# A change to a kernel

A Trainium2 kernel in raw Bass. Each change is traced through the code before it is run; then its result is given, and at the end why.

## The kernel

This version passes the check below. Parts that the changes do not touch are left out, as marked.

~~~python
from contextlib import ExitStack
import concourse.bass as bass
from concourse import mybir
F32 = mybir.dt.float32
BF16 = mybir.dt.bfloat16
I32 = mybir.dt.int32
F32R = mybir.dt.float32r
ALU = mybir.AluOpType
ACT = mybir.ActivationFunctionType
AX = mybir.AxisListType.X
P = 128
NODES, D = 3125, 128
# ... lines 13 to 16 left out
NV = NT + NBLK - 1
VB = 5
NB = NV // VB
DEPTH = 3
SB = 4
NS = -(-NV // SB)
# ... lines 23 to 28 left out
HEADS, C = 4, 32
# ... lines 30 to 34 left out
SH, RAD = 18, 22
# ... lines 36 to 70 left out
VPG = P // 8
RG = -(-NV // VPG)
ROWS_RING = 5
GROUPS = ((0, 0, 64), (0, 64, 128), (1, 0, 64), (1, 64, 128), (2, 0, 64), (2, 64, 96), (2, 96, 128), (3, 0, NV - 3 * P))
DSLOT = 64
assert CB * CHUNKS == NBLK
assert GRP * NSRC >= NODES and all((s * 73 + 36) >> 11 == s * SUBW // NSRC for s in range(SUBS))
assert NB * VB == NV and (NB - PEEL) % DEPTH == 0 and AV <= BANKS - 1 and AB * AV < GA * P and SLOTS % 2 == 0 and NVA == NT + SUBS - 1 and SPAN * P <= 4096 and SUBS % PER_BLK == 0 and OBLK == 2 and OVER < P
def gnn_program(nc, x, edge_ids, last_dst, edge_attrs, species, w1a, w1b, b1, w2, row_params, wlr, wup,
                wr1, wr2, wdn_a, wdn_b, wsk, out):
    ctx = ExitStack()
    with ctx:
        def sb(name, shape, dt=F32):
            return ctx.enter_context(nc.sbuf_tensor(name, shape, dt))
        def sem(name):
            return ctx.enter_context(nc.semaphore(name))
        def dram(name, shape, dt=F32):
            return nc.dram_tensor(name, shape, dt).ap()
        tables = [dram(f"table{i}", [NPAD, D]) for i in range(2)]
        adjacency = dram("adjacency", [SBLK, P, ABLK])
# ... lines 91 to 97 stand in the diff
        SIZES = {}
        def place(name, shape, dt=F32):
            SIZES[name] = (sum(SIZES[n][1] for n in SIZES), -(-(shape[1] * shape[2] * shape[3] if len(shape) == 4 else shape[1] * shape[2] if len(shape) == 3 else shape[1]) // 8) * 8)
            return sb(name, shape, dt)
        ALL_W = 44208
        with nc.sbuf_tensor("ALL_R", [P, ALL_W], F32R) as ALL_R:
            pass
        HB = place("HB", [P, NBLK * HW])
        H = HB[:, 0:NBLK * D].rearrange("p (b d) -> p b d", b=NBLK)
        HT_AT = NV * 8 + NPAD + 136
        RX = place("RX", [P, HT_AT + 2 * NV * HEADS + 80])
        HT = (RX, HT_AT)
        with nc.sbuf_tensor("HOT_R", [P, 2 * VB * NSRC], F32R) as HOT_R:
            pass
        SCR = place("SCR", [P, 7688])
        AT = place("AT", [P, ROWS, NV + 1])
# ... lines 114 to 117 left out
        G = place("G", [P, DEPTH, VB, D])
# ... lines 119 to 122 left out
        low_sums = sb("low_sums", [P, 2, HW])
        sum_words = low_sums[0:1, 0, 0:NS].bitcast(I32)
        node_of_row = sb("node_of_row", [P, OBLK, NBLK])
        jumps = sb("jumps", [P, OVER])
        src_idx = sb("src_idx", [P, NV + 1], I32)
        block_words = sb("block_words", [1, NB], I32)
        ident = sb("ident", [P, P])
        ident_b = sb("ident_b", [P, P], BF16)
        iota_i = sb("iota_i", [P, P], I32)
        iota = sb("iota", [P, P])
        iota_h = sb("iota_h", [P, NSRC + P], mybir.dt.int16)
        zeros_b = sb("zeros_b", [P, KEYS], BF16)
        stv = sb("stv", [P, 8, GA])
        stvi = sb("stvi", [P, GA], I32)
        bv = sb("bv", [P, GA])
        small = sb("small", [P, 8, NBLK])
        inv_deg = sb("inv_deg", [P, 2, NBLK])
        no_edges = sb("no_edges", [P, NBLK])
        self_score = sb("self_score", [P, NBLK, HEADS])
        node_max = sb("node_max", [P, NBLK, HEADS])
        self_prob = sb("self_prob", [P, NBLK, HEADS])
        means = sb("means", [P, NBLK, 32])
        tv = sb("tv", [P, 6, VG])
        tvi = sb("tvi", [P, VG], I32)
        vrow = sb("vrow", [4, P], I32)
        rowi = begins[0:1, 0:2 * NT + 600].bitcast(I32)
        rowf = begins[0:1, 2 * NT + 600:4 * NT + 600]
        ones_row = sb("ones_row", [1, P])
        w1a_s, w2_s, wup_s = (sb(n, [P, D]) for n in ("w1a_s", "w2_s", "wup_s"))
        w1b_s = sb("w1b_s", [32, D])
        b1_s = sb("b1_s", [P, 1])
# ... lines 154 to 160 stand in the diff
        def view(t, offset, dims, parts=P, dt=None):
            t, at = t if isinstance(t, tuple) else (t, 0)
            width = 1
            for n in t.shape[1:]:
                width *= n
            return bass.AP(t, offset + at, [[width, parts]] + [list(d) for d in dims])
        def adj(slot):
            return lambda c, m: exact((RX, slot * ABLK + c * m), [[1, m]])
        def first_adj(b):
            at = b % RING * P if b < NBLK else (RING + b - NBLK) * P
            return lambda c, m: exact((RX, c * WIDE + at), [[1, m]])
        H0 = view(HB, 0, [[HW, NBLK], [1, HW]])
        HIGH0_AT = 2 * VB * NSRC
        PART1_AT = SH * (NV + 1)
        IN_AT = (ROWS * (NV + 1) - PART1_AT) // D - NBLK
        assert HIGH0_AT + NPAD <= 7680 and (NBLK - IN_AT) * D + OBLK * 2 * HW <= 4 * NT + 600
# ... lines 177 to 186 left out
        def exact(at, dims, parts=P):
            tensor, offset = at
            name = [n for n, u in (("HB", HB), ("RX", RX), ("SCR", SCR), ("AT", AT), ("EI", EI), ("G", G), ("begins", begins)) if u is tensor][0]
            return bass.AP(ALL_R, SIZES[name][0] + offset, [[ALL_W, parts]] + [list(d) for d in dims])
        def both(p, c, w):
            first, second = (high(p, c), low(p, c)) if p else (low(p, c), high(p, c))
            gap = exact(second, [[1, 1]]).offset - exact(first, [[1, 1]]).offset
            return exact(first, [[gap, 2], [1, w]])
        def part(at):
            return exact(at, [[1, D]]).bitcast(F32)
# ... lines 197 to 205 left out
        assert 2 * NT + 602 + AB * BANK_W <= 4 * NT + 600 and (HOTS - 16) * KEYS // 2 <= 2 * NT + 602 and BANK_W % 4 == 0
        WIDE = (RING * PER_BLK + OVER) * SUBW
        KEY_AT = 22 * (NV + 1)
        assert NBLK * WIDE <= SIZES["RX"][1] + NPAD + 1280 and ROWS * (NV + 1) - KEY_AT >= 16 * KEYS // 2
        assert all((m * 171 >> 12) == m // (RING * PER_BLK) for m in range(SUBS))
        def wide(at, n):
            return exact((RX, 0), [[WIDE, NBLK], [1, 64 * SUBW]])[:, :, bass.ds(at, n)]
# ... lines 213 to 215 left out
        def key_rows(g):
            return view(G, g * 2 * P, [[1, 2 * P]])
# ... lines 218 to 220 left out
        def src_hot(v):
            return view(G, v % HOTS * P // 2, [[1, P // 2]]).bitcast(BF16)
# ... lines 223 to 246 left out
        assert sum(BATCH_OF, []) == list(range(NB))
# ... lines 248 to 258 left out
        assert 2 * NSRC + LA <= 1280
# ... lines 260 to 274 left out
        def fill_copy(f):
# ... lines 276 to 280 left out
            else:
                w = min(P, NV + 1 - g * P)
                row = (0, 4, 8, 12, SH)[j - 2]
# ... lines 284 to 294 left out
        assert GROUPED_AT <= DEPTH * VB * (D + P) - 4 * VB * LA
        def grouped(p, j):
            return GROUPED_R[:, (2 * p + j) * VB * LA:(2 * p + j + 1) * VB * LA]
        def OHD(p):
            return view(G, OHD_AT + p * VB * P // 2, [[1, VB * P // 2]]).bitcast(BF16).rearrange("p (v n) -> p v n", v=VB)
        def attr_parts(p):
            return view(G, PARTS3_AT + p * VB * 24, [[1, VB * 24]]).bitcast(BF16).rearrange("p (v n) -> p v n", v=VB)
        Z_AT = 0
        ROWS_AT = 2 * VB * D
        RADIAL_AT = ROWS_AT + (ROWS_RING - DEPTH) * VB * D
        NEAR_AT = 5888
        assert RADIAL_AT + RG * P <= 7680 and NEAR_AT + DEPTH * VB * P // 2 <= SH * (NV + 1)
        def score_rows(i):
            return view(G, i * VB * D, [[D, SB], [1, D]]) if i < DEPTH else view(SCR, ROWS_AT + (i - DEPTH) * VB * D, [[D, SB], [1, D]])
# ... lines 309 to 314 stand in the diff
        BACK = 6
        assert RB_AT + BACK * SB * D <= ROWS * (NV + 1)
        LAST_AT = 6848
        LASTM_AT = LAST_AT + P
        KEEP_AT = LASTM_AT + HEADS * len(GROUPS)
        DIF_AT, ARG_AT, FACTOR_AT = KEEP_AT + 8, KEEP_AT + 12, KEEP_AT + 16
        CARRY_AT = 7200
        assert FACTOR_AT + HEADS <= CARRY_AT and CARRY_AT + 2 * P <= SH * (NV + 1)
        PRE_AT, SUF_AT, SIDE_AT, STATIC_AT = 512, 1024, 1536, 1792
        ROW_W = NV + 1
        assert STATIC_AT + 3 * ROW_W <= NBLK * HW
        SCAN_AT = RADIAL_AT + RG * P
        assert SCAN_AT + 4 * ROW_W <= 7688
        DENS, Z_PS = NPAD, 7 * 512
        assert DENS + 8 * NBLK <= Z_PS
        STARTS = [g * P + p0 for g, p0, _ in GROUPS]
        SIZE = [min(SB, NV - SB * j) for j in range(NS)]
        GROUP_OF = [max(i for i in range(len(GROUPS)) if STARTS[i] <= SB * j) for j in range(NS)]
        FIRST_SUM = [GROUP_OF.index(i) for i in range(len(GROUPS))]
        RATED = [-(-(g * P + p1) // SB) for g, p0, p1 in GROUPS]
        assert all(v % SB == 0 for v in STARTS)
        SUM_STEPS = []
        for j, i in enumerate(GROUP_OF):
            k = RATED[i] + 6
            if j:
                here = SUM_STEPS[-1]
                full = SUM_STEPS.count(here) >= (3 if here >= NS else 2 if here % 4 == 3 else 1)
# ... lines 342 to 344 left out
        assert all(SUM_STEPS[FIRST_SUM[i]] < RATED[i + 1] + 5 for i in range(len(GROUPS) - 1))
        sums_at = lambda k: [j for j in range(NS) if SUM_STEPS[j] == k]
        group_at = lambda k, d: [i for i in range(len(GROUPS)) if RATED[i] + 1 + d == k]
        def rows_of(t, first, n, offset, dims):
# ... lines 349 to 352 left out
            return bass.AP(t, first * width + offset + at, [[width, n]] + [list(d) for d in dims])
        def back_rows(j):
            return AT, RB_AT + j % BACK * SB * D
        PAD = 96
        assert 2 * SB * PAD <= NBLK * 32 and DENS + 8 * (NBLK - 1) + PAD <= Z_PS
        def padded(j):
            return means, j % 2 * SB * PAD
        def OHS(j):
            return view(AT, SPECIES_AT + NPAD + SPECIES * OUTW + j % DEPTH * SB * P, [[P, SB], [1, P]])
# ... lines 362 to 368 left out
        U_AT = T_AT + 3 * VB * C
        CH_AT = U_AT + VB * C
        W_AT = CH_AT + DEPTH * P
# ... lines 372 to 374 left out
        assert HM_AT + 2 * SPECIES * 2 * P <= SH * (NV + 1)
        SKIP_STEP = 3
        assert SKIP_STEP * (NBLK + 1) < NB - DEPTH
        KEPT = 20
        def skip_sum(b):
            return view(AT, (SH + 4) * (NV + 1) + b * OUTW, [[1, OUTW]]) if b < KEPT else view(HB, (b - KEPT) * OUTW, [[1, OUTW]])
        assert KEPT * OUTW <= (ROWS - SH - 4) * (NV + 1)
        def bc(ap_tensor, offset, dims, parts=P):
            return view(ap_tensor, offset, dims, parts)
        S = {}
        def s(name):
            if name not in S:
                S[name] = sem(name)
            return S[name]
        block = ctx.enter_context(nc.Block())
        def batches(eng, body):
            for k in range(NB):
                body(k, k % DEPTH, k // DEPTH)
        uses = lambda p: (NB - 1 - p) // DEPTH + 1
        def before(p, m):
            return (p - 1, m) if p else (DEPTH - 1, m - 1)
        def late(k, n):
            return not (isinstance(k, int) and k < n)
        def written(n):
# ... lines 399 to 408 stand in the diff
        passes = ["score", "conv"]
        @block.sync
        def _(sp):
            sp.dma_start(rowi[:, 0:NT], last_dst).then_inc(s("last_loaded"), 16)
            sp.wait_ge(s("constants_made"), 1)
            sp.dma_start(X[:, 0:NBLK - 1, :], x[0:(NBLK - 1) * P, :].rearrange("(b p) d -> p b d", p=P)).then_inc(s("x_loaded"), 16)
            sp.dma_start(X[0:NODES - (NBLK - 1) * P, NBLK - 1, :], x[(NBLK - 1) * P:NODES, :]).then_inc(s("x_loaded"), 16)
            sp.wait_ge(s("blocks_turned"), 1)
            sp.dma_start(block_of_visit, vrow[:, 0:P]).then_inc(s("blocks_out"), 16)
            sp.wait_ge(s("blocks_out"), 16)
            sp.dma_start(rowi[:, 2 * NT:2 * NT + VW], block_of_visit.rearrange("g v -> (g v)").rearrange("(o n) -> o n", o=1)).then_inc(s("blocks_in"), 16)
            def store_radial_rows(g):
# ... lines 421 to 431 left out
            sp.dma_start(vector_rows, view(AT, (SH + 1) * (NV + 1), [[1, 3 * (NV + 1)]])).then_inc(s("vectors_moved"), 16)
# ... lines 433 to 442 left out
            for n, (i, b, slot, fetch, last) in enumerate(STEPS):
                if n == 2 * SBLK + RING + 1:
                    sp.wait_ge(s("block_updated"), 2 * NBLK)
                    sp.dma_start(view(AT, (SH + 1) * (NV + 1), [[1, 3 * (NV + 1)]]), vector_rows).then_inc(s("vectors_moved"), 16)
                if fetch:
                    sp.wait_ge(s("block_summed"), last + 1)
                    m = NBLK * ROWS_OF[b]
                    sp.dma_start(exact((RX, slot * ABLK), [[1, m]]).bitcast(F32), adjacency[b][:, 0:m]).then_inc(s(f"block_moved{slot}"), 16)
            SP_HIDDEN = RG // 2 + DEPTH + 2
            def load_rows(j):
                v, w = SB * j, SIZE[j] * D
                sp.wait_ge(s(f"rows_stored{j % ROWS_RING}"), 16 * (j // ROWS_RING + 1))
                if j >= BACK:
                    sp.wait_ge(s("sum_done"), j - BACK + 1)
# ... lines 457 to 460 left out
            for i in range(2):
# ... lines 462 to 466 left out
                if i == 0:
# ... lines 468 to 470 left out
                    sp.dma_start(radial, radial_rows.rearrange("v (a e) -> (v a) e", e=P)[0:RG * P, :].rearrange("(g p) e -> p g e", p=P)).then_inc(s("radial_loaded"), 16)
                    sp.wait_ge(s("radial_zeroed"), 1)
                    for j in range(VPG):
                        sp.dma_start(wr1_s[8 * j:8 * j + 8, 8 * j:8 * j + 8], wr1.rearrange("(a q) c -> a q c", q=VB)[:, 0, 0:8]).then_inc(s("radial_loaded"), 16)
                    for k in range(NS + DEPTH):
                        if k < NS:
                            if k >= DEPTH:
                                sp.wait_ge(s("z_hot"), k - DEPTH + 1)
                            w = SIZE[k] * P
                            sp.dma_start(near(k % DEPTH)[:, 0:w], dst_in_block[k * SB * P:k * SB * P + w].partition_broadcast(P)).then_inc(s(f"near_in{k % DEPTH}"), 16)
                        if k >= DEPTH:
                            n = k - DEPTH
                            slot, w = n % ROWS_RING, SIZE[n] * D
                            sp.wait_ge(s(f"score_gathered{slot}"), 16 * SB * (n // ROWS_RING) + 16 * SIZE[n])
# ... lines 485 to 505 stand in the diff
                sp.wait_ge(s("result_ready"), piece_no + 1)
                sp.dma_start(out[b0 * P:b1 * P, :].rearrange("(b p) d -> p b d", p=P), X[:, b0:b1, :]).then_inc(s("out_written"), 16)
            sp.dma_start(out[(NBLK - 1) * P:NODES, :], X[0:NODES - (NBLK - 1) * P, NBLK - 1, :]).then_inc(s("out_written"), 16)
            sp.wait_ge(s("out_written"), 16 * (len(END_PARTS) + 1))
            sp.wait_ge(s("table_written"), written(2))
        @block.gpsimd
        def _(pool):
            pool.memset(X[:, NBLK - 1, :], 0.0).then_inc(s("constants_made"), 1)
            pool.iota(iota_i[:], pattern=[[1, P]], base=0, channel_multiplier=0).then_inc(s("constants_made"), 1)
            pool.iota(tvi[:], pattern=[[P, VG]], base=0, channel_multiplier=1).then_inc(s("constants_made"), 1)
            pool.iota(stvi[:], pattern=[[P, GA]], base=0, channel_multiplier=1).then_inc(s("constants_made"), 1)
            pool.iota(rowi[:, NT:2 * NT], pattern=[[1, NT]], base=0, channel_multiplier=0).then_inc(s("constants_made"), 1)
# ... lines 518 to 527 left out
            for g in range(GA):
                at = bass.IndirectOffsetOnAxis(ap=stvi[:, g:g + 1], axis=0)
                pool.indirect_dma_start(built_ids(g), None, edge_ids, at).then_inc(s("built_ids_in"), 16)
            pool.wait_ge(s("tiles_found"), 1)
            for g in range(VG):
                at = bass.IndirectOffsetOnAxis(ap=tvi[:, g:g + 1], axis=0)
                pool.indirect_dma_start(id_rows(g), None, edge_ids, at).then_inc(s("ids_in"), 16)
            for g in range(VG):
                at = bass.IndirectOffsetOnAxis(ap=tvi[:, g:g + 1], axis=0)
# ... lines 537 to 539 left out
                pool.indirect_dma_start(view(SCR, (g % 2) * N_ATTR * P, [[1, N_ATTR * P]]), None, edge_attrs, at).then_inc(s(f"attrs_in{g % 2}"), 16)
            pool.memset(wr1_s[:], 0.0).then_inc(s("radial_zeroed"), 1)
            pool.wait_ge(s("idx_made"), 1)
            pool.wait_ge(s("table_written"), written(1))
            for k in range(NS):
                i, m = k % ROWS_RING, k // ROWS_RING
                if k >= ROWS_RING:
                    pool.wait_ge(s("z_read"), k - ROWS_RING + 1)
                    pool.wait_ge(s(f"rows_stored{i}"), 16 * m)
                for q in range(SIZE[k]):
                    v = SB * k + q
                    pool.indirect_dma_start(score_rows(i)[:, q], None, tables[0],
# ... lines 552 to 557 stand in the diff
                    if late(k, DEPTH):
                        pool.wait_ge(s("messages_ready"), k - DEPTH + 1)
                    for q in range(VB):
                        pool.indirect_dma_start(G[:, p, q, :], None, tables[i],
                                                bass.IndirectOffsetOnAxis(ap=src_idx[:, VB * k + q:VB * k + q + 1], axis=0)
                                                ).then_inc(s(f"{name}_gathered{p}"), 16)
                batches(pool, gather)
        @block.scalar
        def _(act):
            load_all(act)
            def deviation(n):
                act.wait_ge(s("var_ready"), n + 1)
                act.activation(small[:, 4, :], small[:, 3, :], ACT.Sqrt).then_inc(s("std_ready"), 1)
            def norm_part(n):
# ... lines 572 to 575 left out
                for b in range(4 * ACT_GROUPS):
                    ins = act.activation(to[:, b, :], X[:, b, :], ACT.Relu, bias=small[:, 2, b:b + 1], scale=small[:, 5, b:b + 1])
                    if b % 4 == 3:
                        ins.then_inc(s("normed_act"), 1)
            def copy_fills(first, last):
                for f in range(first, last):
                    act.wait_ge(s("fill_turned"), f + 1)
                    dst, src = fill_copy(f)
                    act.copy(dst, src).then_inc(s("fill_copied_act"), 1)
            act.wait_ge(s("constants_made"), 11)
            copy_fills(0, KINDS_AT)
            for g in range(GA):
                w = min(P, NVA + 1 - g * P)
                act.wait_ge(s("keys_turned"), g + 1)
                act.copy(KS[:, :, g * P:g * P + w], PS[:, key_bank(g), 0:2 * P].rearrange("p (j v) -> p j v", j=2)[:, :, 0:w]).then_inc(s("keys_copied"), 1)
# ... lines 591 to 595 left out
            for j in range(BANKS // 2):
                act.copy(banks(j), zeros2).then_inc(s("banks_zeroed"), 2)
            norm_part(0)
            def copy_means(g):
                w = min(4, NBLK - 4 * g) * P
                act.wait_ge(s("means_turned"), g + 1)
                act.copy(view(SCR, g * 512, [[1, w]], 32), PS[0:32, 4 + g % 2, 0:w]).then_inc(s("mt_ready"), 1)
            def copy_picked(g):
                act.wait_ge(s("mt_ready"), 7 + g)
                act.wait_ge(s("src_means_picked"), g + 2)
                act.copy(view(SCR, g * NSRC, [[1, NSRC]], 16), PS[0:16, 6 + g % 2, 0:NSRC]).then_inc(s("mt_ready"), 1)
            def dst_hot(k):
# ... lines 608 to 610 left out
                act.copy(attr_parts(p)[:, :, 0:16], view(AT, VB * k, [[1, VB], [NV + 1, 16]]))
                for q in range(VB):
                    ins = act.activation(OHD(p)[:, q], iota[:], ACT.Abs, bias=view(EI, 3 * VW + VB * k + q, [[1, 1]]), scale=-1.0)
                ins = act.activation(hot_src(p, VB - 1), iota_h[:, 0:NSRC], ACT.Abs, bias=view(EI, 2 * VW + VB * k + VB - 1, [[1, 1]]), scale=-1.0)
                ins.then_inc(s("dst_hot"), 1)
                act.wait_ge(s("dst_hot"), 2 * k + 1)
                act.activation(hot_src(p, VB - 1), hot_src(p, VB - 1), ACT.Relu, bias=1.0, scale=-1.0)
                act.activation(OHD(p), OHD(p), ACT.Relu, bias=1.0, scale=-1.0).then_inc(s("dst_hot"), 1)
            def copy_low(n):
# ... lines 620 to 624 left out
                act.copy(low_sums[0:ROWS_OF[b], n % 2, 0:w], PS[0:ROWS_OF[b], n % 2, 0:w]).then_inc(s("low_copied"), 1)
            def select_over(n):
# ... lines 627 to 630 left out
                for j in range(OBLK):
                    tile = view(sel_tile(OBLK * u + j), 0, [[1, P]])
                    act.activation(tile, iota[:], ACT.Abs, bias=node_of_row[:, j, b:b + 1], scale=-1.0).then_inc(s("sel_made"), 1)
                    act.wait_ge(s("sel_made"), 2 * (OBLK * u + j) + 1)
                    act.activation(exact(sel_tile(OBLK * u + j), [[1, P]]), tile, ACT.Relu, bias=1.0, scale=-1.0).then_inc(s("sel_made"), 1)
            act.wait_ge(s("near_stored"), 16 * VG)
            for j in range(SLOTS // 2):
# ... lines 638 to 642 left out
                for q in range(2):
                    to = wide(((word >> (10 + 6 * q)) & 63) << 4, SUBW)
                    ins = act.copy(to, view(PS, (2 * j + q) % BANKS * 512, [[SUBW, NBLK], [1, SUBW]]))
                ins.then_inc(s("pair_copied"), 1)
                if j < (SLOTS - BANKS) // 2:
                    act.wait_ge(s("pair_copied"), j + 1)
                    act.copy(banks(j), zeros2).then_inc(s("banks_zeroed"), 2)
# ... lines 650 to 668 left out
            act.wait_ge(s("weights_loaded"), W_ALL)
# ... lines 670 to 674 left out
            def sum_one_hot(j):
                v, n = SB * j, SIZE[j]
                if j >= DEPTH:
                    act.wait_ge(s("sum_done"), j - DEPTH + 1)
                hot = OHS(j)
                for q in range(n):
                    ins = act.activation(hot[:, q], iota[:], ACT.Abs, bias=view(EI, 3 * VW + v + q, [[1, 1]]), scale=-1.0)
                ins.then_inc(s("sum_distance"), 1)
                i = GROUP_OF[j]
                act.wait_ge(s("probs_ready"), i + 1)
                act.wait_ge(s("maxima_placed"), 2 * i + 1)
                if j >= 2:
                    act.wait_ge(s("sum_done"), j - 1)
                act.copy(view(*padded(j), [[PAD, n], [HEADS, 2], [1, HEADS]]), view(HT, v * HEADS, [[HEADS, n], [MS_AT, 2], [1, HEADS]]))
                act.wait_ge(s("sum_distance"), j + 1)
                hot = hot.rearrange("p a b -> p (a b)")[:, 0:n * P]
                act.activation(hot, hot, ACT.Relu, bias=1.0, scale=-1.0).then_inc(s("sum_hot"), 1)
            act.wait_ge(s("sum_words_made"), 1)
# ... lines 693 to 698 stand in the diff
                    if i:
                        act.wait_ge(s("maxima_placed"), 2 * i)
                        act.activation(view(AT, FACTOR_AT, [[1, HEADS]]), view(AT, ARG_AT, [[1, HEADS]]), ACT.Exp).then_inc(s("factor_ready"), 1)
                for j in sums_at(k):
                    sum_one_hot(j)
                for i in group_at(k, 3):
                    g, p0, p1 = GROUPS[i]
                    probs = view(HT, STARTS[i] * HEADS, [[1, (p1 - p0) * HEADS]])
                    act.wait_ge(s("below_max"), 2 * i + 2)
                    act.activation(probs, probs, ACT.Exp).then_inc(s("probs_ready"), 1)
            act.wait_ge(s("self_below_max"), 1)
            act.activation(self_exp, self_exp, ACT.Exp).then_inc(s("self_prob_ready"), 1)
            for half, (b0, b1) in enumerate(HALVES):
                act.wait_ge(s("elu_arg"), half + 1)
                act.activation(XR[:, b0:b1, :], H[:, b0:b1, :], ACT.Relu, scale=-1.0).then_inc(s("elu_exp"), 1)
                act.wait_ge(s("elu_exp"), 2 * half + 1)
                act.activation(XR[:, b0:b1, :], XR[:, b0:b1, :], ACT.Exp, scale=-1.0).then_inc(s("elu_exp"), 1)
            norm_part(3)
            for g in range(1, 7, 2):
                act.wait_ge(s("up_made"), g + 1)
                act.activation(view(RX, XL_AT + g * 512, [[1, 4 * P]]), PS[:, g, :], ACT.Copy, scale=32.0 ** -0.5).then_inc(s("up_copied_act"), 1)
            def conv(k, p, m):
                if late(k, 1):
# ... lines 722 to 728 stand in the diff
                    ins = act.activation(OH[:, p, q, :], iota[:], ACT.Abs, bias=view(EI, 3 * VW + VB * k + q, [[1, 1]]), scale=-1.0)
                ins.then_inc(s("conv_distance"), 1)
                b = k // SKIP_STEP - 1
                if k % SKIP_STEP == 1 and 0 <= b < NBLK:
                    act.wait_ge(s("skip_made"), b + 1)
                    act.activation(skip_sum(b), PS[:, 7, 0:OUTW], ACT.Copy, scale=0.5 * 32.0 ** -0.5).then_inc(s("skip_copied"), 1)
                act.wait_ge(s("conv_distance"), k + 1)
                oh = OH[:, p].rearrange("p a b -> p (a b)")
                act.activation(oh, oh, ACT.Relu, bias=1.0, scale=-1.0).then_inc(s("conv_hot"), 1)
            batches(act, conv)
            weights_and_hot(NB - 1, LAST[0])
            def gate_part(piece_no):
# ... lines 741 to 743 left out
                act.activation(gates, gates, ACT.Silu).then_inc(s("gates_ready"), 1)
            for b in range(NBLK):
# ... lines 746 to 748 left out
                act.activation(view(SCR, AC_AT + (b % 4) * 256, [[1, 256]]), PS[:, b % 4, 0:256], ACT.Copy, scale=SUM_SCALE).then_inc(s("final_copied"), 1)
# ... lines 750 to 754 left out
        def _(dve):
# ... lines 756 to 768 left out
            def norm(n):
# ... lines 770 to 782 left out
                for b in range(4 * ACT_GROUPS, NBLK):
                    ins = dve.tensor_scalar(to[:, b, :], X[:, b, :], mean_var[:, b, 0:1], small[:, 5, b:b + 1], ALU.subtract, ALU.mult)
# ... lines 785 to 820 left out
            done(dve.tensor_tensor(stv[:, 2, 0:2], bv[:, 0:2], stv[:, 1, 0:2], ALU.subtract))
# ... lines 822 to 826 left out
            done(dve.tensor_tensor(stv[:, 3, 0:2], stv[:, 1, 0:2], turn, ALU.subtract))
# ... lines 828 to 838 left out
            done(dve.tensor_tensor(stv[:, 3, :], bv[:], stv[:, 0, :], ALU.subtract))
# ... lines 840 to 853 left out
            done(dve.tensor_tensor(tv[:, 3, :], tv[:, 0, :], tv[:, 2, :], ALU.subtract))
# ... lines 855 to 872 left out
            done(dve.tensor_tensor(in_order, jumps[0:1], iota[0:1, 1:1 + OVER], ALU.subtract))
# ... lines 874 to 880 left out
            keys_of = lambda i: view(G, i * P, [[2 * P, GA], [1, P]])
# ... lines 882 to 921 left out
            dve.tensor_scalar(invalid_neg[:], vb, 1.0, BIG, ALU.subtract, ALU.mult)
# ... lines 923 to 945 left out
            done(dve.tensor_tensor(over_sub, jumps[:], iota[:, 1:1 + OVER], ALU.subtract))
# ... lines 947 to 954 left out
            high0, low0 = exact((SCR, HIGH0_AT), [[D, NBLK], [1, D]]), exact((HB, 0), [[HW, NBLK], [1, D]])
            dve.memset(exact((SCR, HIGH0_AT + NBLK * D), [[1, 2]]).bitcast(F32), 0.0)
            dve.memset(exact((HB, D), [[HW, NBLK], [1, HW - D]]).bitcast(F32), 1.0)
            for j in range(OBLK):
                dve.memset(exact(over_sums(j), [[1, 2 * HW]]).bitcast(F32), 0.0)
            dve.tensor_copy(high0, H0[:, :, 0:D])
            done(dve.tensor_tensor(X[:], X[:], H0[:, :, 0:D], ALU.add))
            done(dve.tensor_tensor(low0, H0[:, :, 0:D], high0.bitcast(F32), ALU.subtract))
# ... lines 963 to 967 left out
            def attr_batch(k):
# ... lines 969 to 972 left out
                member = view(G, GROUP_AT, [[GRP, VB], [1, GRP], [0, SA]])
                part16 = lambda j: attr_parts(p)[:, :, j * 16:(j + 1) * 16]
                left = view(G, LEFT_AT, [[16, VB], [1, 16]])
                half = lambda at: view(G, at, [[SA, VB], [1, SA]])
                by_group = lambda at: view(G, at, [[SA, VB], [0, GRP], [1, SA]])
# ... lines 978 to 980 left out
                dve.tensor_tensor(view(G, GROUP_AT, [[GRP, VB], [1, GRP]]), view(iota, 0, [[0, VB], [1, GRP]]),
# ... lines 982 to 986 left out
                split = mark(dve.tensor_tensor(half(LOW_AT), attrs(SA), half(HIGH_AT), ALU.subtract))
                dve.tensor_tensor(into(0), member, by_group(HIGH_AT), ALU.mult)
                dve.wait_ge(s("dst_hot"), 2 * k + 1)
                left_made = mark(dve.tensor_tensor(left, attrs(16), part16(0), ALU.subtract))
# ... lines 991 to 995 left out
                left_made = mark(dve.tensor_tensor(left, left, part16(1), ALU.subtract))
# ... lines 997 to 1000 left out
            def split_sums(n):
# ... lines 1002 to 1007 left out
                if i == 0:
                    dve.tensor_copy(exact((tensor, at + D), [[1, HW - D]], m), lower[:, D:HW])
                dve.tensor_tensor(scratch[0:m], PS[0:m, n % 2, w:w + D], lower[:, 0:D], ALU.add).then_inc(s("sums_split"), 1)
                dve.wait_ge(s("sums_split"), n + 1)
                done(dve.tensor_copy(exact((tensor, at), [[1, D]], m), scratch[0:m]))
                dve.tensor_tensor(exact((tensor, at + w), [[1, D]], m), scratch[0:m], exact((tensor, at), [[1, D]], m).bitcast(F32),
                                  ALU.subtract).then_inc(s("over_split"), 1)
                dve.wait_ge(s("over_split"), OBLK * i + b - NBLK + 1)
            def update_node(n):
# ... lines 1017 to 1031 left out
                if i < LAYERS - 1:
                    split = mark(dve.tensor_copy(exact(high(1 - p, b), [[1, D]]), scratch))
                added = dve.scalar_tensor_tensor(X[:, b, :], scratch, 1.0 / (1.0 + i), X[:, b, :], ALU.mult, ALU.add)
                if i < LAYERS - 1:
                    added = mark(added)
                    dve.wait_ge(s("dve_step"), split)
                    dve.tensor_tensor(exact(low(1 - p, b), [[1, D]]), scratch, part(high(1 - p, b)), ALU.subtract).then_inc(s("block_updated"), 1)
# ... lines 1039 to 1077 left out
            dve.wait_ge(s("weights_loaded"), W_ALL)
            row = lambda i: rows_s[:, i * D:(i + 1) * D]
            dve.tensor_tensor(row(3), row(3), row(2), ALU.add)
            dve.tensor_tensor(row(4), row(4), row(2), ALU.subtract)
# ... lines 1082 to 1126 left out
            def rate(k):
                z = lambda j, dims: view(SCR, Z_AT + j % 2 * VB * D, dims)
                if k < NS:
                    i, n = k % ROWS_RING, SIZE[k]
                    dve.wait_ge(s(f"score_gathered{i}"), 16 * SB * (k // ROWS_RING) + 16 * n)
# ... lines 1132 to 1135 left out
                if 1 <= k <= NS:
# ... lines 1137 to 1143 left out
                if k < NS:
# ... lines 1145 to 1147 left out
                if 1 <= k <= NS:
                    dve.wait_ge(s("dve_step"), weighted)
                    dve.tensor_reduce(view(HT, SB * HEADS * (k - 1), [[1, n1 * HEADS]]), z(k - 1, [[C, n1 * HEADS], [1, C]]), AX, ALU.add).then_inc(s("scored"), 1)
# ... lines 1151 to 1158 left out
            def join_ends():
# ... lines 1160 to 1171 left out
                for b in range(1, len(GROUPS)):
                    keep = view(AT, KEEP_AT + b, [[1, 1]])
                    dve.scalar_tensor_tensor(keep, PS[:, 3, STARTS[b]:STARTS[b] + 1], 1.0, keep, ALU.subtract, ALU.mult)
# ... lines 1175 to 1179 left out
            def pack_words():
                dve.wait_ge(s("blocks_in"), 32)
                at = SPECIES_AT + NPAD + SPECIES * OUTW
                word = sum_words[0:1, 0:NS]
                shifted = view(AT, at + VW, [[1, NS]], 1).bitcast(I32)
                block = lambda q: view(AT, at + q, [[SB, NS]], 1).bitcast(I32)
                done(dve.tensor_copy(word, block(0)))
                for q in range(1, SB):
# ... lines 1188 to 1236 left out
            def below_maxima(i):
# ... lines 1238 to 1244 left out
                done(dve.tensor_tensor(e, e, m, ALU.subtract))
                dve.tensor_scalar(e, e, 0.0, None, ALU.min).then_inc(s("below_max"), 1)
            def place_maxima(i):
                g, p0, p1 = GROUPS[i]
                n, v0 = p1 - p0, STARTS[i]
                if i:
# ... lines 1251 to 1253 left out
                    dve.tensor_tensor(dif, view(PS, Z_PS + 12, [[1, HEADS]]), dif, ALU.subtract).then_inc(s("turned_read"), 1)
# ... lines 1255 to 1260 left out
            def rescale(i):
                v = STARTS[i] - 1
                word = dve.value_load(sum_words[0:1, v // SB:v // SB + 1])
                block = (word >> (5 * (v % SB))) & 31
# ... lines 1265 to 1267 left out
                dve.wait_ge(s("sum_done"), FIRST_SUM[i])
                acc = PSF[:, bass.ds(at, D)].rearrange("p (h c) -> p h c", h=HEADS)
                dve.tensor_tensor(acc, acc, view(AT, FACTOR_AT, [[1, HEADS], [0, C]]), ALU.mult)
                both = PSF[:, bass.ds(dens, 8)]
                dve.tensor_tensor(both[:, 0:HEADS], both[:, 0:HEADS], view(AT, FACTOR_AT, [[1, HEADS]]), ALU.mult)
                dve.tensor_tensor(both[:, HEADS:8], both[:, HEADS:8], view(AT, ARG_AT, [[1, HEADS]]), ALU.subtract).then_inc(s("rescaled"), 1)
            def weigh(j):
                i, v, n = GROUP_OF[j], SB * j, SIZE[j]
# ... lines 1276 to 1278 left out
                dve.tensor_tensor(rows, rows, view(HT, v * HEADS, [[HEADS, n], [1, HEADS], [0, C]]), ALU.mult).then_inc(s("weighed"), 1)
            done(dve.memset(view(means, 0, [[1, 2 * SB * PAD]]), 0.0))
            pack_words()
            list_ends()
            for k in range(DEPTH):
                hot_by_dst(k)
            join_ends()
            dve.memset(PS[:, 0:5, :], 0.0)
            dve.memset(PS[:, 6, :], 0.0)
            for k in range(N_STEPS):
                rate(k)
                if k + DEPTH < NS:
# ... lines 1291 to 1298 stand in the diff
                        rescale(GROUP_OF[j])
                    weigh(j)
            sums8 = view(PS, DENS, [[8, NBLK], [1, 8]])
            old, own = (view(SCR, j * HEADS * NBLK, [[HEADS, NBLK], [1, HEADS]]) for j in range(2))
            done(dve.tensor_tensor(old, self_score[:], view(no_edges, 0, [[1, NBLK], [0, HEADS]]), ALU.mult))
            dve.wait_ge(s("sum_done"), NS)
            done(dve.tensor_tensor(old, old, sums8[:, :, 4:8], ALU.add))
            done(dve.tensor_tensor(node_max[:], self_score[:], old, ALU.max))
            dve.tensor_tensor(own, self_score[:], node_max[:], ALU.subtract)
            dve.tensor_tensor(old, old, node_max[:], ALU.subtract).then_inc(s("self_below_max"), 1)
            dve.wait_ge(s("self_prob_ready"), 1)
            done(dve.tensor_tensor(node_max[:], old, sums8[:, :, 0:4], ALU.mult))
# ... lines 1311 to 1348 left out
            dve.wait_ge(s("species_ready"), 1)
# ... lines 1350 to 1353 left out
            def where_to_add(k):
                word = dve.value_load(block_words[0:1, bass.ds(k, 1)])
# ... lines 1356 to 1366 left out
            def message(k, p, m):
                g0 = p * VB * D
                m0 = M_AT + p * VB * MSG
                w0 = W_AT + p * VB * P
                y = lambda dims: view(AT, (SH + 1) * (NV + 1) + VB * k, dims)
# ... lines 1372 to 1377 left out
                dve.wait_ge(s("conv_weights"), k + 1)
                dve.tensor_tensor(view(SCR, T_AT, [[96, VB], [C, 3], [1, C]]), view(G, g0 + C, [[D, VB], [C, 3], [1, C]]),
                                  y([[1, VB], [NV + 1, 3], [0, C]]), ALU.mult)
                dve.tensor_tensor(view(SCR, C_AT, [[C, VB], [1, C]]), view(G, g0, [[D, VB], [1, C]]), view(SCR, w0 + 64, [[P, VB], [1, C]]), ALU.mult).then_inc(s("conv_parts"), 1)
                dve.tensor_tensor(view(SCR, m0, [[MSG, VB], [1, C]]), view(G, g0, [[D, VB], [1, C]]), view(SCR, w0, [[P, VB], [1, C]]), ALU.mult)
# ... lines 1383 to 1389 left out
                dve.tensor_tensor(view(SCR, m0 + 64, [[MSG, VB], [64, 3], [1, C]]), view(G, g0 + C, [[D, VB], [C, 3], [1, C]]),
# ... lines 1391 to 1425 left out
        def _(pe):
# ... lines 1427 to 1485 left out
            for k in range(AB):
# ... lines 1487 to 1489 left out
                for q in range(min(AV, NVA - AV * k)):
                    v = AV * k + q
                    pe.wait_ge(s("visit_hot"), v + 1)
                    pe.matmul(PSF[:, bass.ds(words[q], KEYS)], src_hot(v), key_hot(v), start=False, stop=False,
                              skip_group_check=True).then_inc(s("visit_built"), 1)
            def attr_sums(k):
# ... lines 1496 to 1503 left out
                for q in range(VB):
                    b = (word >> (5 * q)) & 31
                    ins = pe.matmul(PSF[:, bass.ds(b * DSLOT + 4 * 512, 48)], OHD(p)[:, q], attr_parts(p)[:, q],
# ... lines 1507 to 1524 left out
            for n, (i, b, slot, fetch, last) in enumerate(STEPS):
# ... lines 1526 to 1537 left out
                if node:
# ... lines 1539 to 1541 left out
                    for j in range(OBLK):
                        ins = pe.matmul(PS[:, n % 2, 0:2 * w], exact(sel_tile(OBLK * u + j), [[1, P]]), exact(over_sums(j), [[1, 2 * w]]),
# ... lines 1544 to 1560 left out
            pe.wait_ge(s("weights_loaded"), W_ALL)
# ... lines 1562 to 1600 left out
            def turned(k):
# ... lines 1602 to 1613 left out
                if k < RG // 2:
                    if k == 0:
                        pe.wait_ge(s("radial_loaded"), 16 * (1 + VPG))
                    else:
                        pe.wait_ge(s("radial_hidden_ready"), k)
                    pe.matmul(PS[:, 5, 0:256], wr1_s[:], view(SCR, RADIAL_AT + k * 256, [[1, 256]]), start=True, stop=True).then_inc(s("hidden_pre_made"), 1)
            def weighted_sums(j):
                i, v, n = GROUP_OF[j], SB * j, SIZE[j]
# ... lines 1622 to 1630 left out
                for q in range(n):
                    b = (word >> (5 * q)) & 31
                    pe.matmul(PSF[:, bass.ds(b * P, P)], OHS(j)[:, q], view(AT, back_rows(j)[1] + q * D, [[1, D]]), start=False, stop=False, skip_group_check=True)
                    ins = pe.matmul(PSF[:, bass.ds(b * 8 + DENS, PAD)], OHS(j)[:, q], view(padded(j)[0], padded(j)[1] + q * PAD, [[1, PAD]]),
                                    start=False, stop=False, skip_group_check=True)
                ins.then_inc(s("sum_done"), 1)
            def turn_scores(i, k):
# ... lines 1638 to 1640 left out
                pe.wait_ge(s("z_read"), min(k + 1, NS))
# ... lines 1642 to 1644 left out
            def turn_ends(i, k):
                pe.wait_ge(s("to_turn"), 3 * i + 1)
                pe.wait_ge(s("z_read"), min(k + 1, NS))
# ... lines 1648 to 1650 left out
            def turn_carries(i, k):
                pe.wait_ge(s("to_turn"), 3 * i + 2)
                pe.wait_ge(s("z_read"), min(k + 1, NS))
# ... lines 1654 to 1656 left out
            def turn_maxima(i, k):
# ... lines 1658 to 1660 left out
                pe.wait_ge(s("z_read"), min(k + 1, NS))
# ... lines 1662 to 1664 left out
            def spread_shift(i, k):
# ... lines 1666 to 1668 left out
                pe.wait_ge(s("z_read"), min(k + 1, NS))
# ... lines 1670 to 1677 left out
            for k in range(N_STEPS + 1):
                for d, turn in enumerate((turn_scores, turn_ends, turn_carries, turn_maxima, spread_shift)):
                    for i in group_at(k, d):
                        turn(i, k)
                if k + 1 < NS:
                    turned(k + 1)
                for j in sums_at(k - 1):
                    weighted_sums(j)
            turn_h(2)
            for b in range(NBLK):
                if b % 4 == 0:
                    pe.wait_ge(s("ht_ready"), 14 + b // 4 + 1)
                ins = pe.matmul(PS[:, b // 4, (b % 4) * P:(b % 4 + 1) * P], HTF[:, b * P:(b + 1) * P], wup_s[:], start=True, stop=True)
                if b % 4 == 3 or b == NBLK - 1:
# ... lines 1692 to 1704 stand in the diff
                b = k // SKIP_STEP - 1
                if k % SKIP_STEP == 0 and 0 <= b < NBLK:
                    skip(b)
            def skip(b):
                if b:
                    pe.wait_ge(s("skip_copied"), b)
                pe.wait_ge(s("by_species"), b // 2 + 1)
                for kind in range(SPECIES):
                    ins = pe.matmul(PS[:, 7, 0:OUTW], view(AT, HM_AT + (b // 2 % 2 * SPECIES + kind) * 2 * P + b % 2 * P, [[1, P]]),
                                    view(AT, SKIP_AT + kind * OUTW, [[1, OUTW]]), start=kind == 0, stop=kind == SPECIES - 1)
                ins.then_inc(s("skip_made"), 1)
            def sums(k, p):
# ... lines 1717 to 1726 left out
            def update(b):
# ... lines 1728 to 1732 left out
                pe.matmul(ps[:, 0:96], sums_t(0), wdna_s[:], start=True, stop=False, skip_group_check=True)
                ins = pe.matmul(ps[:, 96:160], sums_t(1), wdnb_s[:], start=True, stop=True, skip_group_check=True)
# ... lines 1735 to 1746 left out
def kernel(x, src, dst, edge_attr_16, edge_attr_4, edge_attr_8, node_type_4, L1_gnn_W1, L1_gnn_b1, L1_gnn_W2, L1_gnn_b2,
# ... lines 1748 to 1770 left out
    wr2 = np.zeros((VB, 8, VB, P), f32)
    for q in range(VB):
        wr1[:, q, q, :] = a(L3_gnn_W_r1)
        wr2[q, :, q, :] = a(L3_gnn_W_r2)
# ... lines 1775 to 1777 left out
    arrays = {
# ... lines 1779 to 1786 left out
        "wup": up, "wr1": wr1.reshape(8 * VB, 8 * VB), "wr2": wr2.reshape(8 * VB, VB, P), "wdn_a": dn_a, "wdn_b": dn_b,
# ... lines 1788 to 1795 left out
~~~

## The check

Each version is built for the chip and then run in the instruction-level simulator with its race detector on. The run must end, and the outputs must be finite and agree with the reference within bounds. A version can fail by a data race, a semaphore race, a deadlock, NaN or inf, wrong values, a read of memory that it has not written, or a refusal by the build. The simulator fills memory that was never written with NaN and refuses most reads of bytes that still belong to an earlier tile. The race detector takes semaphore waits and drains, with what follows from them, as order. Queue order serves between TensorE's matmuls and transposes, except in the row-tile case below; on another engine it does not order a compute instruction's write after an earlier compute instruction's read, whatever the distance. It also counts as data races, when nothing orders them, two engines on one PSUM bank and 32-partition quadrant, reads included; two matmuls from different row tiles of one tiling mode into one bank and quadrant; and two Pool instructions in which different Q7 cores both read or both write the same 16 partitions, the cores being counted from each operand's start partition. A wait on an engine's compute instruction covers its earlier compute instructions. Most reads of SBUF or PSUM bytes last written under another tensor's name are refused, padding included.

## Change 1, to the kernel above

~~~diff
--- before.py
+++ after.py
@@ -91,7 +91,7 @@
         vector_rows = dram("vector_rows", [P, 3 * (NV + 1)])
         gathered_rows = dram("gathered_rows", [P, NV * D])
         radial_rows = dram("radial_rows", [VG * P, 8 * P])
-        radial_hidden = dram("radial_hidden", [VPG * RG * 8, P])
+        hidden_parts = [dram(f"hidden_part{i}", [VPG * RG * 8, P]) for i in range(2)]
         dst_in_block = dram("dst_in_block", [VG * P * P], mybir.dt.int16)
         block_of_visit = dram("block_of_visit", [VG, P], I32)
         X = sb("X", [P, NBLK, D])
@@ -154,7 +154,7 @@
         rows_s = sb("rows_s", [P, 5 * D])
         wlr_s = sb("wlr_s", [P, 2 * D])
         wr1_s = sb("wr1_s", [P, P])
-        wr2_s = sb("wr2_s", [8 * VB, VB, P])
+        wr2_s = sb("wr2_s", [2 * 8 * VB, VB, P])
         wdna_s, wdnb_s = sb("wdna_s", [P, 96]), sb("wdnb_s", [P, 64])
         PS = ctx.enter_context(nc.psum_tensor("PS", [P, 8, 512], F32))
         PSF = PS[:, :, :].rearrange("p a b -> p (a b)")
@@ -309,6 +309,12 @@
         def near(i):
             return view(AT, NEAR_AT + i * VB * P // 2, [[1, SB * P // 2]]).bitcast(mybir.dt.int16)
         radial = view(SCR, RADIAL_AT, [[P, RG], [1, P]])
+        def high_piece(c):
+            return exact((G, SB * D + c % DEPTH * 2 * VB * D), [[VB * D, 2], [1, P]])
+        high_stores = lambda i: len(range(i, RG // 2, DEPTH))
+        R2_AT = NEAR_AT
+        r2_part = lambda i: exact((AT, R2_AT + i * VB * P), [[1, VB * P]], 2 * 8 * VB)
+        assert R2_AT + 2 * VB * P <= SH * (NV + 1) and RG % 2 == 0
         END_AT = 2 * NV * HEADS
         SPECIES_AT = 0
         RB_AT = (SH + 4) * (NV + 1)
@@ -399,10 +405,11 @@
             return 16 * CHUNKS * n
         def load_all(eng):
             for t, a in ((w1a_s, w1a), (w1b_s, w1b), (b1_s, b1), (w2_s, w2), (wlr_s, wlr), (wup_s, wup),
-                         (wr2_s, wr2), (wdna_s, wdn_a), (wdnb_s, wdn_b)):
+                         (wr2_s[0:8 * VB], wr2), (wdna_s, wdn_a), (wdnb_s, wdn_b)):
                 eng.dma_start(t[:], a).then_inc(s("weights_loaded"), 16)
+            eng.dma_start(wr2_s[8 * VB:2 * 8 * VB], wr2).then_inc(s("weights_loaded"), 16)
             eng.dma_start(rows_s[:], row_params.partition_broadcast(P)).then_inc(s("weights_loaded"), 16)
-        W_ALL = 10 * 16
+        W_ALL = 11 * 16
         HALVES = ((0, 13), (13, NBLK))
         END_PARTS = ((0, 8), (8, 15), (15, 20), (20, NBLK))
         turn_bank = lambda n, g: g if n else (0, 1, 7)[g % 3]
@@ -485,21 +492,28 @@
                             sp.dma_start(gathered_rows[:, n * SB * D:n * SB * D + w], score_rows(slot).rearrange("p a b -> p (a b)")[:, 0:w]).then_inc(s(f"rows_stored{slot}"), 16)
                             for j in sums_at(n + 2):
                                 load_rows(j)
+                        c = k - DEPTH - 2
+                        if 0 <= c < RG // 2:
+                            sp.wait_ge(s("radial_hidden_ready"), c + 1)
+                            sp.dma_start(hidden_parts[0].rearrange("(g p) e -> p g e", p=P)[:, 2 * c:2 * c + 2], high_piece(c).bitcast(F32)).then_inc(s(f"hidden_moved{c % DEPTH}"), 16)
                         if k == SP_HIDDEN:
-                            sp.wait_ge(s("radial_hidden_ready"), RG // 2)
-                            sp.dma_start(radial_hidden.rearrange("(g p) e -> p g e", p=P), radial).then_inc(s("hidden_stored"), 16)
+                            sp.wait_ge(s("hidden_split"), RG // 2)
+                            sp.dma_start(hidden_parts[1].rearrange("(g p) e -> p g e", p=P), exact((SCR, RADIAL_AT), [[P, RG], [1, P]]).bitcast(F32)).then_inc(s("hidden_stored"), 16)
                     for k in range(NS + 2, N_STEPS):
                         for j in sums_at(k):
                             load_rows(j)
                     for i in range(ROWS_RING):
                         sp.wait_ge(s(f"rows_stored{i}"), 16 * len(range(i, NS, ROWS_RING)))
                     sp.wait_ge(s("hidden_stored"), 16)
+                    for i in range(DEPTH):
+                        sp.wait_ge(s(f"hidden_moved{i}"), 16 * high_stores(i))
                 if i == 1:
                     def load_hidden(k, p, m):
                         if late(k, DEPTH):
                             sp.wait_ge(s("conv_weights_made"), k - DEPTH + 1)
-                        sp.dma_start(bc(SCR, CH_AT + p * P, [[1, P]], 8 * VB),
-                                     radial_hidden[bass.ds(k * 8 * VB, 8 * VB), :]).then_inc(s(f"hidden_back{p}"), 16)
+                        for i in range(2):
+                            sp.dma_start(exact((SCR, CH_AT + p * P), [[1, P]], 2 * 8 * VB)[i * 8 * VB:(i + 1) * 8 * VB].bitcast(F32),
+                                         hidden_parts[i][k * 8 * VB:(k + 1) * 8 * VB, :]).then_inc(s(f"hidden_moved{p}"), 16)
                     batches(sp, load_hidden)
             for piece_no, (b0, b1) in enumerate(END_PARTS):
                 b1 = min(b1, NBLK - 1)
@@ -552,6 +566,11 @@
                                             bass.IndirectOffsetOnAxis(ap=src_idx[:, v:v + 1], axis=0)).then_inc(s(f"score_gathered{i}"), 16)
             pool.wait_ge(s("species_loaded"), 32)
             pool.tensor_copy(view(AT, SPECIES_AT, [[1, NPAD]]), view(AT, SPECIES_AT, [[1, NPAD]]).bitcast(I32)).then_inc(s("species_ready"), 1)
+            pool.wait_ge(s("weights_loaded"), W_ALL)
+            pool.wait_ge(s("sum_done"), NS)
+            pool.tensor_copy(r2_part(0), view(wr2_s, 0, [[1, VB * P]], 2 * 8 * VB)).then_inc(s("species_ready"), 1)
+            pool.wait_ge(s("species_ready"), 2)
+            pool.tensor_tensor(r2_part(1), view(wr2_s, 0, [[1, VB * P]], 2 * 8 * VB), r2_part(0).bitcast(F32), ALU.subtract).then_inc(s("species_ready"), 1)
             for i, name in ((1, "conv"),):
                 pool.wait_ge(s("table_written"), written(i + 1))
                 def gather(k, p, m):
@@ -693,6 +712,10 @@
             for k in range(N_STEPS):
                 if 1 <= k <= RG // 2:
                     act.wait_ge(s("hidden_pre_made"), k)
+                    if k > DEPTH:
+                        act.wait_ge(s(f"hidden_moved{(k - 1) % DEPTH}"), 16 * ((k - 1) // DEPTH))
+                        act.wait_ge(s("hidden_split"), k - DEPTH)
+                    act.activation(high_piece(k - 1), view(PS, 5 * 512, [[P, 2], [1, P]]), ACT.Silu, scale=8.0 ** -0.5)
                     act.activation(view(SCR, RADIAL_AT + (k - 1) * 256, [[1, 256]]), PS[:, 5, 0:256], ACT.Silu,
                                    scale=8.0 ** -0.5).then_inc(s("radial_hidden_ready"), 1)
                 for i in group_at(k, 4):
@@ -722,7 +745,7 @@
                     weights_and_hot(k - 1, before(p, m)[0])
             def weights_and_hot(k, p):
                 act.wait_ge(s("conv_weights_made"), k + 1)
-                act.copy(bc(SCR, W_AT + p * VB * P, [[1, VB * P]]), bc(PS, 5 * 512, [[1, VB * P]])).then_inc(s("conv_weights"), 1)
+                act.copy(bc(SCR, W_AT + p * VB * P, [[1, VB * P]]), bc(PS, 5 * 512 + P, [[1, VB * P]])).then_inc(s("conv_weights"), 1)
                 if late(k, DEPTH):
                     act.wait_ge(s("message_sums"), VB * (k - DEPTH + 1))
                 for q in range(VB):
@@ -1291,8 +1314,11 @@
                     hot_by_dst(k + DEPTH)
                 if k < VG:
                     begin(k)
+                if 2 <= k <= RG // 2 + 1:
+                    dve.wait_ge(s("radial_hidden_ready"), k - 1)
+                    chunk = exact((SCR, RADIAL_AT + (k - 2) * 2 * P), [[P, 2], [1, P]])
+                    dve.tensor_tensor(chunk, radial[:, 2 * (k - 2):2 * (k - 1)], high_piece(k - 2).bitcast(F32), ALU.subtract).then_inc(s("hidden_split"), 1)
                 if k == RG // 2 + 1:
-                    dve.wait_ge(s("radial_hidden_ready"), RG // 2)
                     dve.memset(PS[:, 5, :], 0.0).then_inc(s("sums_zeroed"), 1)
                 for j in sums_at(k):
                     if j in FIRST_SUM[1:]:
@@ -1692,13 +1718,15 @@
                     ins.then_inc(s("up_made"), 1)
             pe.wait_ge(s("up_copied"), 4)
             pe.wait_ge(s("up_copied_act"), 3)
+            pe.wait_ge(s("species_ready"), 3)
             def conv(k, p, m):
-                pe.wait_ge(s(f"hidden_back{p}"), 16 * (m + 1))
+                pe.wait_ge(s(f"hidden_moved{p}"), 16 * high_stores(p) + 32 * (m + 1))
                 if late(k, 1):
                     pe.wait_ge(s("conv_weights"), k)
-                for q, n in ((0, 4), (4, 1)):
-                    ins = pe.matmul(view(PS, 5 * 512 + q * P, [[1, n * P]]), view(SCR, CH_AT + p * P, [[1, P]], 8 * VB),
-                                    view(wr2_s, q * P, [[1, n * P]], 8 * VB), start=True, stop=True)
+                for q, n in ((0, 3), (3, 2)):
+                    for i in range(2):
+                        ins = pe.matmul(view(PS, 5 * 512 + P + q * P, [[1, n * P]]), exact((SCR, CH_AT + p * P), [[1, P]], 2 * 8 * VB),
+                                        exact((AT, R2_AT + i * VB * P + q * P), [[1, n * P]], 2 * 8 * VB), start=i == 0, stop=i == 1)
                 ins.then_inc(s("conv_weights_made"), 1)
                 if late(k, 2):
                     sums(k - 2, before(*before(p, m))[0])
~~~

### Trace

1. Hunks in order.
 - DRAM `radial_hidden` becomes `hidden_parts[0..1]`, same shape.
 - `wr2_s` goes from 40 to 80 partitions, same bytes per partition.
 - New `high_piece` (G and beyond), `high_stores`, `r2_part` in AT at 5888, and an assert.
 - `load_all`: wr2 loaded twice, `W_ALL` 11*16.
 - SP: per-chunk stores of high pieces on `hidden_moved{i}`, whole store of the low part after `hidden_split`, two loads per batch.
 - Pool: copy and subtract of r2, on `species_ready`.
 - ACT: second Silu into `high_piece`; the weights copy shifts by P columns.
 - DVE: a subtract per chunk on `hidden_split`.
 - PE: four matmuls with K = 80, waits on `hidden_moved{p}` and `species_ready`.

2. Sizes. NODES 3125 gives NBLK 25. `RG % 2 == 0`, NV > 384 and `SCAN_AT + 4 * ROW_W <= 7688` with RADIAL_AT = 1280 + 2*640 = 2560 leave RG = 26, so RG//2 = 13 and NV is between 401 and 416. NV = 415 (NB 83, NS 104) is used below.

3. `W_ALL`: the tuple lists nine loads, plus the second wr2 and rows_s: 11. All printed waits use `W_ALL`. Both wr2 destinations are [40, 5, 128], like the source.

4. Placement of `high_piece(c)`: word 512 + (c%3)*1280, two runs of 128 at distance 640. c=0: 512..640 and 1152..1280. c=1: 1792..1920 and 2432..2560. c=2: 3072..3200 and 3712..3840. Do the gathered rows overlap? `score_rows(i)` for i<3 takes i*640..i*640+512 of G, so 512..640, 1152..1280 and 1792..1920 are gaps. Past 1920 lies the one-hot buffer, if it follows G as `DEPTH * VB * (D + P)` in the GROUPED assert suggests; with slots of 640 and SB = 4 used, its gaps are 2432, 3072 and 3712, exactly the remaining pieces. The lines of `hot_by_dst` and of the placement are left out, so this rests on the matching strides.

5. Reuse of the high slots. ACT at k=1,2,3 writes c=0,1,2. At k=4 (c=3) it waits `hidden_moved0` >= 16 and `hidden_split` >= 1. The first is SP's store of c=0, the second DVE's read of c=0. At k=7: `hidden_moved0` >= 32, `hidden_split` >= 4. At k=13 (c=12): `hidden_moved0` >= 64, four stores c=0,3,6,9. Correct. The first write at k=1 follows `hidden_pre_made` 1, and PE before it had waited for `radial_loaded`, so older PE use of G is behind it.

6. SP stores. c = k-5, so c=0 at k=5 and c=12 at k=17; each waits `radial_hidden_ready` >= c+1, whose increment sits on the second Silu. A wait on it covers the earlier ACT instruction too. At `SP_HIDDEN` = 18 SP waits `hidden_split` >= 13, then stores the low parts. DVE runs k=2..14, 13 increments. DRAM shapes: 16*26*8 = 3328 = 26*128 rows; `[:, 2c:2c+2]` is [128,2,128], equal to the piece.

7. DVE chunk: waits `radial_hidden_ready` >= k-1 for chunk k-2, reads `radial` under SCR (written by ACT under SCR), reads the high piece under ALL_R (written so), writes the low part in place under ALL_R. SP reads it under ALL_R. No name is crossed. The subtract has matching start partitions. At k=14 the wait value is 13, which is the removed `RG // 2` wait before the memset of bank 5. PE's overwrite of bank 5 still waits `radial_hidden_ready` >= k, after both Silus.

8. Can the new waits close a cycle? ACT step k needs SP iteration k+1. That iteration waits `z_hot` >= k-1 (DVE step k-5), the gather of n = k-2, and ready >= k-3. The gather of k-2 needs `z_read` k-6 and an older store. DVE step k needs ACT step k-1, hence SP iteration k, which needs only older DVE steps. `load_rows` can wait on `sum_done`, but sums start at RATED[0]+6 = 22, after iteration 18. No cycle.

9. `hidden_moved` totals: high_stores = 5, 4, 4. SP waits for 80, 64, 64 at the end of i=0, and for `hidden_stored`, before any load, so the DRAM read follows all writes as the Trainium skill's DMA page requires (wait for the full count before a dependent DMA). In conv k=0: PE waits 80+32; both loads give 32. k=3: 80+64, and those loads are issued only after `conv_weights_made` >= 1, which follows PE's wait at 112. k=82 (p=1, m=27): 64+896. Increments of different rounds cannot fill one another's wait.

10. Later overwrites of the pieces. Pool's conv gather fills G after `table_written` written(2). The table store lines are left out; if SP issues them in the i=1 turn they follow SP's waits of step 9. ACT's writes of OH follow `conv_weights_made` 1, hence PE's wait on loads issued after those SP waits. The old row stores need the same chain, through the `rows_stored` waits placed beside the new ones.

11. r2 in AT: 5888..7168 on 80 partitions; 7168 <= 18*416 = 7488. Earlier users: near slots 5888..6848, LAST_AT 6848 up, FACTOR near 7024. Pool waits `sum_done` >= NS. The last sum follows all PE turns (last spread at k=109, its sums from 110 on), ACT's factor and the last `weigh` of DVE, whose increment covers earlier DVE work. In conv, HM takes 2*4*2*128 = 2048 words. HM_AT is left out; if it follows the skip weights at 3200+640 = 3840, it ends at exactly 5888. y and `skip_sum` begin above 7488. No overlap is visible.

12. Pool instructions. Both r2 instructions work from partition 0 on the same 80, so each core reads its own partitions. `species_ready` 2 is awaited between the write and the read. DVE's wait for 1 is met by the older copy, always first; PE's wait for 3 by the subtract. wr2_s is awaited through `W_ALL`, and both halves are loaded. No PSUM operand goes to Pool. Up to the subtract Pool does not need anything that PE does after its new wait, so PE is not locked.

13. Conv loads go to partitions 0..40 and 40..80 of CH under ALL_R, bitcast to F32, so no casting DMA from SP. Columns CH_AT are unchanged; the extra partitions had the same column users as the first 40. Slot reuse waits `conv_weights_made` k-2 as before.

14. PSUM. q=0, n=3: words 2688..3072, bank 5 columns 128..512. q=3, n=2: 3072..3328, bank 6 columns 0..256. Each stays in one bank. i=0 starts and i=1 accumulates before the next q, in another bank, so no `first_mm` clears a live sum. ACT copies 640 from 2688, exactly the written range. Bank 6 was already used by this output; is its 128..256 range someone else's? Printed conv users are bank 7 (skip) and banks 0 to 3 (ACT's copies in the final part); the output lines of `sums` and the bank of `update` are left out. An owner there on another engine would already have needed bank ordering.

15. Arithmetic: stationary rows are [h; l], moving rows [R; R] then [r; r]: the sum is (h+l)(R+r). K = 80 on both operands, both float32r, widths even. Values agree with fp32 closely.

16. Weighing: counts, slot reuse, names and the start flags all close. The riskiest new access is ACT's write of `high_piece` between live row slots; it closes by the 640/512 strides and by the waits on `hidden_moved` and `hidden_split`. Remaining doubt lies in left-out placements (the one-hot buffer, HM_AT, bank 6) and in builder checks. The forecast is a pass.

Verdict before the run: it passes the check (chance of passing: 80 in 100).

### Result

The version passed the check. It also gave the right result on a Trainium2 chip.

## Why change 1 passed

A near version read memory that it had not written, or went out of bounds:

~~~text
RuntimeError: Attempt to read data for sbuf tensor ALL_R (id: 7) accessed memory that's potentially conflicting with
  - SCR (line 84, 
~~~

From that version to this one:

~~~diff
--- before.py
+++ after.py
@@ -499,5 +499,5 @@
                         if k == SP_HIDDEN:
                             sp.wait_ge(s("hidden_split"), RG // 2)
-                            sp.dma_start(hidden_parts[1].rearrange("(g p) e -> p g e", p=P), radial).then_inc(s("hidden_stored"), 16)
+                            sp.dma_start(hidden_parts[1].rearrange("(g p) e -> p g e", p=P), exact((SCR, RADIAL_AT), [[P, RG], [1, P]]).bitcast(F32)).then_inc(s("hidden_stored"), 16)
                     for k in range(NS + 2, N_STEPS):
                         for j in sums_at(k):
@@ -513,5 +513,5 @@
                             sp.wait_ge(s("conv_weights_made"), k - DEPTH + 1)
                         for i in range(2):
-                            sp.dma_start(SCR[i * 8 * VB:(i + 1) * 8 * VB, CH_AT + p * P:CH_AT + (p + 1) * P],
+                            sp.dma_start(exact((SCR, CH_AT + p * P), [[1, P]], 2 * 8 * VB)[i * 8 * VB:(i + 1) * 8 * VB].bitcast(F32),
                                          hidden_parts[i][k * 8 * VB:(k + 1) * 8 * VB, :]).then_inc(s(f"hidden_moved{p}"), 16)
                     batches(sp, load_hidden)
@@ -1318,5 +1318,5 @@
                     dve.wait_ge(s("radial_hidden_ready"), k - 1)
                     chunk = exact((SCR, RADIAL_AT + (k - 2) * 2 * P), [[P, 2], [1, P]])
-                    dve.tensor_tensor(chunk, chunk.bitcast(F32), high_piece(k - 2).bitcast(F32), ALU.subtract).then_inc(s("hidden_split"), 1)
+                    dve.tensor_tensor(chunk, radial[:, 2 * (k - 2):2 * (k - 1)], high_piece(k - 2).bitcast(F32), ALU.subtract).then_inc(s("hidden_split"), 1)
                 if k == RG // 2 + 1:
                     dve.memset(PS[:, 5, :], 0.0).then_inc(s("sums_zeroed"), 1)
~~~

The easiest place to break was the name under which each byte is written and then read. The check refuses most reads of bytes last written under another tensor's name. ACT's second Silu writes the radial chunk through `view(SCR, RADIAL_AT + (k - 1) * 256, ...)`, so under SCR. DVE reads it through `radial[:, 2 * (k - 2):2 * (k - 1)]`, also SCR, and writes the difference through `exact(...)`, which is ALL_R. SP then stores it through `exact((SCR, RADIAL_AT), ...)`, and the loads write CH through `exact`, the name under which PE's matmul reads its stationary operand.

The near version differs in three reads or writes: SP stored `radial` (SCR) after an ALL_R write, the loads wrote `SCR[...]` before PE's ALL_R read, and DVE read `chunk.bitcast(F32)` (ALL_R) after ACT's SCR write. The message names a read under ALL_R that conflicts with SCR. That fits the DVE read, likely the first met, and also PE's read of CH; SP's store would have been a read under SCR. The message does not name the instruction. The rule comes from the check's text and the message. Of the new data itself, order is kept by `radial_hidden_ready`, `hidden_split`, `hidden_stored` and `hidden_moved`, and for the split of wr2 by `species_ready`.

The trace in hindsight. The forecast was right. Step 7 decided it for the radial words ("No name is crossed"), and step 13 for CH, though it names only the loads' side.

Step 11 is unsupported, not shown false, where it says "2*4*2*128 = 2048 words": the value of SPECIES is not printed, so the 4 is assumed, and "ends at exactly 5888" rests on that 4 and on the left-out HM_AT.

Step 2's NV = 415 is a choice within a range. Step 4 rests on the left-out placement of the one-hot buffer, step 10 on the left-out table store, step 14 on the left-out `sums`. In the simulator the pass settles the doubts about the G gaps, HM_AT, bank 6 and the builder; the correct result on the chip supports the values there.

To carry over. When a change splits a buffer in place under an alias tensor, check for every reader, DMA stores included, that it uses the name under which those bytes were last written, whether by an engine or by a DMA load.
